# A change to a kernel

A Trainium2 kernel in raw Bass. Each change is traced through the code before it is run; then its result is given, and at the end why.

## The inputs

From the reference program:

~~~python
kernel_name = 'mk_gnn_preln_d4_gnn_r32_75fcd3'
~~~

The reference program's inputs, by name, type and shape:

~~~text
x: float32 [3125, 128]
src: int32 [100000]
dst: int32 [100000]
edge_type_16: int32 [100000]
edge_weight: float32 [100000]
L0_gnn_beta: float32 [1]
L0_gnn_eps: float32 [1]
L1_gnn_W1: float32 [128, 128]
L1_gnn_att_src1: float32 [4, 32]
L1_gnn_att_dst1: float32 [4, 32]
L1_gnn_b1: float32 [128]
L1_gnn_W2: float32 [128, 128]
L1_gnn_att_src2: float32 [4, 32]
L1_gnn_att_dst2: float32 [4, 32]
L1_gnn_b2: float32 [128]
L2_gnn_W: float32 [3, 128, 128]
L2_gnn_b: float32 [3, 128]
L2_gnn_gamma: float32 [3, 128]
L2_gnn_beta: float32 [3, 128]
L3_gnn_rel_weights: float32 [16, 128, 128]
L3_gnn_w_lin: float32 [128, 128]
L3_gnn_b_lin: float32 [128]
~~~

## The kernel

This version passes the check below. Parts that the changes do not touch are left out, as marked.

~~~python
from contextlib import ExitStack, contextmanager
import concourse.bass as bass
from concourse import mybir
FP32 = mybir.dt.float32
I32 = mybir.dt.int32
BF16 = mybir.dt.bfloat16
ALU = mybir.AluOpType
ACT = mybir.ActivationFunctionType
AX = mybir.AxisListType
P = 128
N_NODES, D = 3125, 128
N_EDGES = 100000
NT = -(-N_NODES // P)
NPAD = NT * P
LAST_ROWS = N_NODES - (NT - 1) * P
NC_ = -(-N_EDGES // P)
FULL_CHUNKS = N_EDGES // P
TAIL = N_EDGES - FULL_CHUNKS * P
CB = -(-NC_ // P)
NPAIRS = NC_ + NT - 1
G = 4
R = 4
U = R * G
B = 8
BITS = 12
BIT = 2.0 ** 50
ITERS = -(-NPAIRS // U)
NPP = CB * P
NPAIRS_PAD = ITERS * U
HEADS, HC = 4, 32
GROW3 = D + 4 * HEADS
N_RELS = 16
EPS = 1e-5
BIG = 2.0 ** 100
PAD_NODE = NPAD - 1
FAR = 1 << 20
NCELLS = NT * NT
NCH = -(-(NC_ + NCELLS) // P) * P
BB = 8
RING = 2 * BB
SELECT = 20
NOWHERE = 1 << 20
WIDE = 5
SEGS = NT // WIDE
BUFS = 2
ROOM = 6
SPOTS = 16
class Chain:
    def __init__(self, eng, sem, base=0):
        self.eng, self.sem, self.n, self.base = eng, sem, 0, base
    def __call__(self, ins):
        self.n += 1
        ins.then_inc(self.sem, 1)
        self.eng.wait_ge(self.sem, self.base + self.n)
@contextmanager
def phase(nc):
    sems = []
    with ExitStack() as ctx:
        def give_back():
            for s in sems:
                nc.sync.sem_clear(s)
                nc.release_semaphore(s)
        ctx.callback(give_back)
        def sb(name, shape, dt=FP32):
            return ctx.enter_context(nc.sbuf_tensor(f"{name}_{nc.next_id()}", shape, dt))
        def ps(name, shape, dt=FP32):
            return ctx.enter_context(nc.psum_tensor(f"{name}_{nc.next_id()}", shape, dt))
        def sem(name, for_pool_dma=False):
# ... lines 69 to 77 left out
def at(i, n=1):
    return bass.ds(i, n)
def setup(nc, a, m):
    with phase(nc) as (sb, ps, sem, block_):
        raw = [sb(f"raw{k}", [P, CB, P], I32) for k in range(3)]
        w_raw = sb("w_raw", [P, CB, P])
        rec = sb("rec", [P, CB, 4, P])
        ev = sb("ev", [P, CB, P])
        bit, bits = sb("bit", [P, CB, P], I32), sb("bits", [P, BITS, CB, P], BF16)
        values = sb("values", [P, 3, CB, P], BF16)
        rec_pair = sb("rec_pair", [P, CB, 4 * P])
        ends = sb("ends", [1, NC_ - 1], I32)
        end_tile = sb("end_tile", [1, NC_ - 1], I32)
# ... lines 91 to 94 left out
        chunk_i = sb("chunk_i", [P, CB], I32)
# ... lines 96 to 98 left out
        tile_i = sb("tile_i", [P, CB], I32)
        scratch = m.h[:, :, :].rearrange("p t f -> p (t f)")
        tile_all_i = sb("tile_all_i", [P, NPP], I32)
        tile_first = scratch[0:1, NPP:2 * NPP]
        keys_all, below = scratch[:, 2 * NPP:2 * NPP + NC_ - 1], sb("below", [P, NC_ - 1])
        tile_row = sb("tile_row", [1, NPP], I32)
        hi_i = sb("hi_i", [P, NPP], I32)
# ... lines 106 to 110 left out
        word, near, own = sb("word", [1, 1 + NPP // G]), sb("near", [1, NPP // G]), sb("own", [1, NPP // G])
        lo_i, lo_b, lo_ready = sb("lo_i", [P, CB, P], I32), sb("lo_b", [P, CB, P], BF16), sem("lo_ready")
# ... lines 113 to 118 left out
        def _(pool):
            kw = dict(allow_small_or_imprecise_dtypes=True)
            nc.gpsimd.iota(m.iota[:, :], [[1, P]], 0, 0, **kw).then_inc(made, 1)
            nc.gpsimd.iota(m.pcol[:, :], [[0, 1]], 0, 1, **kw).then_inc(made, 1)
            nc.gpsimd.iota(jcol[:, :], [[P, CB]], 0, 1, **kw).then_inc(made, 1)
            nc.gpsimd.iota(chunk_no[:, :], [[1, NC_ - 1]], 0, 0, **kw).then_inc(made, 1)
# ... lines 125 to 130 left out
            for b in range(CB):
                pool.indirect_dma_start(rec_pair[:, b, :], None, m.rec_dram[:, :],
                                        bass.IndirectOffsetOnAxis(ap=chunk_i[:, b:b + 1], axis=0)).then_inc(recs_in, 16)
        @block.sync
        def _(sp):
# ... lines 136 to 148 left out
            sp.dma_start(m.rec_dram.rearrange("(b c) k -> c b k", c=P), rec[:, :, :, :].rearrange("p b k e -> p b (k e)")).then_inc(stored, 16)
# ... lines 150 to 155 left out
            for dram, tile, n in ((m.bits_dram, bits, BITS), (m.values_dram, values, 3)):
                for k in range(n):
                    sp.dma_start(dram[k, :].rearrange("(b c e) -> c b e", c=P, e=P), tile[:, k, :, :]).then_inc(stored, 16)
# ... lines 159 to 162 left out
        def _(dve):
# ... lines 164 to 171 left out
            v.tensor_scalar(m.ident[:, :], m.iota[:, :], m.pcol[:, 0:1], None, ALU.is_equal)
# ... lines 173 to 179 left out
            step(v.tensor_copy(rec[:, :, 0, :], raw[0][:, :, :]))
            step(v.tensor_copy(rec[:, :, 1, :], raw[1][:, :, :]))
            step(v.tensor_copy(rec[:, :, 2, :], w_raw[:, :, :]))
            step(v.tensor_copy(rec[:, :, 3, :], raw[2][:, :, :]))
            step(v.tensor_scalar(ev[:, :, :], w_raw[:, :, :], m.beta[:, 0:1], None, ALU.mult))
            v.scalar_tensor_tensor(rec[:, :, 3, :], rec[:, :, 3, :], float(NPAD), rec[:, :, 0, :], ALU.mult, ALU.add).then_inc(rec_ready, 1)
# ... lines 186 to 189 left out
            step(v.tensor_tensor(tile_f[:, :], jcol[:, :], chunk_f[:, :], ALU.subtract))
            step(v.tensor_scalar(tile_128[:, :], tile_f[:, :], float(P), None, ALU.mult))
            step(v.tensor_scalar(tile_cap[:, :], tile_f[:, :], float(NT - 1), None, ALU.min))
# ... lines 193 to 200 left out
            for k in range(1, G):
                step(v.tensor_tensor(own[:, :], tile_first[:, k::G], tile_first[:, 0::G], ALU.subtract))
# ... lines 203 to 205 left out
            step(v.tensor_scalar(own[:, :], tile_first[:, 0::G], float(D), None, ALU.mult))
# ... lines 207 to 213 left out
            for b in range(CB):
                last = v.tensor_scalar(rec_pair[:, b, P:2 * P], rec_pair[:, b, P:2 * P], tile_128[:, b:b + 1], None, ALU.subtract)
# ... lines 216 to 235 left out
            step(v.scalar_tensor_tensor(m.lo_col[:, :], m.hi_col[:, :], -float(P), m.src_col[:, :], ALU.mult, ALU.add))
        @block.tensor
        def _(pe):
            pe.wait_ge(local, 1)
            pe.wait_ge(rec_ready, 1)
            for b in range(CB):
# ... lines 242 to 248 left out
                nc.tensor.transpose(psum[:, 1, 0, :], rec[:, b, 0, :], m.ident[:, :])
                nc.tensor.transpose(psum[:, 1, 1, :], ev[:, b, :], m.ident[:, :]).then_inc(turned, 1)
def source_softmax(nc, m):
    blocks = -(-NC_ // B)
    blocks += blocks % 2
    assert blocks * B <= NPP
    W2 = 2 * NT
    with phase(nc) as (sb, ps, sem, block_):
# ... lines 257 to 264 left out
        moved = sb("moved", [P, 2, B, 3 * NT])
# ... lines 266 to 280 left out
        hi_pair_i, hi_pair = sb("hi_pair_i", [P, NPAIRS_PAD], I32), sb("hi_pair", [P, NPAIRS_PAD])
# ... lines 282 to 290 left out
        def _(pool):
            sort_edges(nc, m, pool, moved_on)
            pool.wait_ge(table_out, 16)
            for j in range(EARLY * LOAD):
                pool.indirect_dma_start(early_row(m, j), None, m.l0_dram[:, :],
                                        bass.IndirectOffsetOnAxis(ap=m.src_pair[:, j:j + 1], axis=0)).then_inc(ahead, 16)
# ... lines 297 to 322 left out
        def _(dve):
# ... lines 324 to 331 left out
            def place(n, b):
                v.tensor_tensor(onehot[:, b, :, :], mid(m.iota[:, :], B), bc(m.lo_col[:, at(n * B, B)], P), ALU.is_equal)
            def begin(n, b):
                cols = at(n * B, B)
                v.tensor_tensor(hi1[:, b, :, :], mid(m.iota[:, 0:NT], B), bc(m.hi_col[:, cols], NT), ALU.is_equal)
# ... lines 337 to 339 left out
                v.tensor_tensor(below[:, b, :], m.ev_col[:, cols], mx[:, b, :], ALU.subtract).then_inc(gap1, 1)
            def complete(n, b):
                dve.wait_ge(exp1, n + 1)
                v.reciprocal(per_mate[:, b, :], mates[:, b, :]).then_inc(shared, 1)
                v.tensor_copy(moved[:, b, :, W2:], hi1[:, b, :, :])
                dve.wait_ge(shared, n * 2 + 1)
                v.tensor_tensor(share[:, b, :], mx[:, b, :], per_mate[:, b, :], ALU.mult).then_inc(shared, 1)
                v.tensor_tensor(moved[:, b, :, 0:NT], hi1[:, b, :, :], bc(ex[:, b, :], NT), ALU.mult)
                dve.wait_ge(shared, n * 2 + 2)
                v.tensor_tensor(moved[:, b, :, NT:W2], hi1[:, b, :, :], bc(share[:, b, :], NT), ALU.mult).then_inc(ready, 1)
            place(0, 0)
            begin(0, 0)
            complete(0, 0)
            place(1, 1)
            begin(1, 1)
            for blk in range(blocks):
# ... lines 356 to 367 left out
                v.tensor_tensor(gap[:, 0:B, :], chunk_max[:, :, :], mid(new_max[:, :], B), ALU.subtract)
                v.tensor_tensor(gap[:, B, :], m.seg_max[:, :], new_max[:, :], ALU.subtract).then_inc(gap2, 1)
                if blk + 2 < blocks:
                    place(blk + 2, b)
# ... lines 372 to 395 left out
            for n in range(rounds):
# ... lines 397 to 402 left out
                v.tensor_tensor(of_tile[:, n % 2, :, :], mid(m.iota[:, 0:NT], B), bc(hi_pair[:, n * B:(n + 1) * B], NT), ALU.is_equal).then_inc(high, 1)
# ... lines 404 to 408 left out
            v.tensor_tensor(top_pair[:, :], m.ev_pair[:, 0:NPAIRS_PAD], top_pair[:, :], ALU.subtract).then_inc(lowered, 1)
# ... lines 410 to 428 left out
        def _(pe):
# ... lines 430 to 439 left out
            def move(n, b):
                pe.wait_ge(ready, n + 1)
                for u in range(B):
                    last = nc.tensor.matmul(psum[:, b, u, 0:3 * NT], onehot[:, b, u, :], moved[:, b, u, :], start=True, stop=True)
# ... lines 444 to 457 left out
                    last = nc.tensor.matmul(psum[:, n % 2, u, 0:3 * NT], turned[:, n % 2, u * P:(u + 1) * P],
                                            max_parts[:, :, :].rearrange("p k t -> p (k t)"), start=True, stop=True)
                last.then_inc(told, 1)
HEAD = 64
def cells(nc, m):
    KB = NCH // P
    with phase(nc) as (sb, ps, sem, block_):
        tile_all_i, tile_all = sb("tile_all_i", [P, NPP], I32), sb("tile_all", [P, NPP])
        tile_col_i, tile_col = sb("tile_col_i", [P, CB], I32), sb("tile_col", [P, CB])
        later, later_b = sb("later", [P, P]), sb("later_b", [P, P], BF16)
        ones, ones_b = sb("ones", [P, P]), sb("ones_b", [P, 1], BF16)
        of_tile = sb("of_tile", [P, CB, NT], BF16)
        tile_of = sb("tile_of", [P, NPP])
        before = sb("before", [P, CB * (CB + 1) // 2, P], BF16)
        hi_i, hi, inside, lo = sb("hi_i", [P, NPP], I32), sb("hi", [P, NPP]), sb("inside", [P, NPP]), sb("lo", [P, NPP])
        strip = sb("strip", [P, NPP, NT], BF16)
        counts = sb("counts", [P, CB, NT], BF16)
        size, size_i, chunks, upto, base, turned = (sb("size", [NT, NT]), sb("size_i", [NT, NT], I32), sb("chunks", [NT, NT]),
                                                    sb("upto", [NT, NT]), sb("base", [NT, NT]), sb("turned", [NT, NT]))
        end, end_i = sb("end", [NT, SEGS]), sb("end_i", [NT, SEGS], I32)
        spread_base = sb("spread_base", [NT, NT, NT])
        first = sb("first", [P, CB, NT])
        row = [r.rearrange("p t f -> p (t f)")[0:1, 0:P * NT] for r in (m.acc[:, :, :], m.acc2[:, :, :])]
        prod = sb("prod", [P, 2, SELECT * NT])
        slot, slot_i, chunk_of = tile_all, hi_i, lo
        kcol = sb("kcol", [P, KB])
        cell = sb("cell", [P, KB])
        scratch = m.h[:, :, :].rearrange("p t f -> p (t f)")
        below = scratch[:, 0:NCELLS]
        number = sb("number", [P, KB], I32)
        row_tile, quarter, within = (sb(n, [P, KB]) for n in ("row_tile", "quarter", "within"))
        codes, code_row = sb("codes", [P, 2, KB]), sb("code_row", [1, NCH])
        need = sb("need", [1, NCH // G])
        word = sb("word", [1, NCH // G])
        total, var, sq = sb("total", [P, NT]), sb("var", [P, NT]), sb("sq", [P, 2, D])
        centred, measured, bent = sem("centred"), sem("measured"), sem("bent")
        placed, var_ready, root, n2, root2, scattered = sem("placed"), sem("var_ready"), sem("root"), sem("n2"), sem("root2"), sem("scattered", True)
        empty = sb("empty", [P, NCH * 3 // 4])[:, :]
        psum = ps("rank", [P, 8, 512])
        tiles_in, numbered, split, totalled, counted, sized, summed, based, spread, offs, taken, ranked, select, d_ = (
            sem(n) for n in ("tiles_in", "numbered", "split", "totalled", "counted", "sized", "summed", "based", "spread", "offs",
                             "taken", "ranked", "select", "d"))
        first_ready, first_out, cell_ready, cell_out, cells_in, blank, blanked, flipped, ends_ready, ends_out, ends_in = (
            sem(n) for n in ("first_ready", "first_out", "cell_ready", "cell_out", "cells_in", "blank", "blanked", "flipped",
                             "ends_ready", "ends_out", "ends_in"))
        row_in = [sem("row_in0"), sem("row_in1")]
        block = block_()
        groups = [range(j, min(j + SELECT, P * b + P)) for b in range(CB) for j in range(P * b, P * b + P, SELECT)]
        per_block = -(-P // SELECT)
        @block.gpsimd
        def _(pool):
            nc.gpsimd.iota(kcol[:, :], [[P, KB]], 0, 1, allow_small_or_imprecise_dtypes=True).then_inc(numbered, 1)
            nc.gpsimd.memset(empty, 1000.0).then_inc(blank, 1)
            pool.wait_ge(blanked, 64)
            pool.wait_ge(placed, 1)
            for j in range(HEAD):
                pool.indirect_dma_start(m.cells_dram[:, :], bass.IndirectOffsetOnAxis(ap=m.place[:, j:j + 1], axis=0), m.rec[:, j, :], None,
                                        bounds_check=P * NCH - 1, oob_is_err=False).then_inc(scattered, 16)
            pool.wait_ge(scattered, 16 * HEAD)
        @block.sync
        def _(sp):
            with nc.allow_non_contiguous_dma(reason="one number a pair"):
                sp.dma_start(tile_col_i[:, :], m.tile_dram.rearrange("(b p) -> p b", p=P)).then_inc(tiles_in, 16)
            sp.dma_start(tile_all_i[:, :], m.tile_dram.rearrange("(o j) -> o j", o=1).to_broadcast([P, NPP])).then_inc(tiles_in, 16)
            sp.wait_ge(blank, 1)
            for k in range(4):
                sp.dma_start(m.cells_dram.rearrange("(q p k) c -> q p (k c)", q=4, p=P)[k], empty).then_inc(blanked, 16)
            sp.wait_ge(first_ready, 1)
            sp.dma_start(m.first_dram.rearrange("(b p) t -> p b t", p=P), first[:, :, :]).then_inc(first_out, 16)
            sp.wait_ge(first_out, 16)
            for b in range(2):
                sp.dma_start(row[b % 2], m.first_dram[b * P:(b + 1) * P, :].rearrange("(o p) t -> o (p t)", o=1)).then_inc(row_in[b % 2], 16)
            sp.wait_ge(cell_ready, 1)
            with nc.allow_non_contiguous_dma(reason="one number a chunk"):
                for k in range(2):
                    sp.dma_start(m.cell_dram[k].rearrange("(b p) -> p b", p=P), codes[:, k, :]).then_inc(cell_out, 16)
            sp.wait_ge(cell_out, 32)
            sp.dma_start(code_row[:, :], m.cell_dram[0].rearrange("(o n) -> o n", o=1)).then_inc(cells_in, 16)
            with nc.allow_non_contiguous_dma(reason="one number of four"):
                sp.dma_start(need[:, :], m.cell_dram[1].rearrange("(o n g) -> o n g", o=1, g=G)[:, :, G - 1]).then_inc(cells_in, 16)
            for b in range(2, CB):
                sp.wait_ge(ranked, per_block * (b - 1))
                sp.dma_start(row[b % 2], m.first_dram[b * P:(b + 1) * P, :].rearrange("(o p) t -> o (p t)", o=1)).then_inc(row_in[b % 2], 16)
            sp.wait_ge(ends_ready, 1)
            with nc.allow_non_contiguous_dma(reason="one number a tile"):
                sp.dma_start(m.ends_dram.rearrange("(p g) -> p g", g=SEGS), end_i[:, :]).then_inc(ends_out, 16)
            sp.wait_ge(ends_out, 16)
            sp.dma_start(m.ends_row[:, :], m.ends_dram.rearrange("(o t) -> o t", o=1)).then_inc(ends_in, 16)
            sp.wait_ge(blanked, 64)
            sp.wait_ge(ends_in, 16)
        @block.vector
        def _(dve):
            v = nc.vector
            step = Chain(dve, d_)
            step(v.memset(ones[:, :], 1.0))
            step(v.memset(ones_b[:, :], 1.0))
            step(v.tensor_scalar(later[:, :], m.iota[:, :], m.pcol[:, 0:1], None, ALU.is_gt))
# ... lines 555 to 558 left out
            step(v.scalar_tensor_tensor(m.rec[:, :, 0], hi[:, 0:NPAIRS_PAD], -float(P), lo[:, 0:NPAIRS_PAD], ALU.mult, ALU.add))
            step(v.tensor_copy(m.rec[:, :, 1], m.loc_pair[:, 0:NPAIRS_PAD]))
            step(v.tensor_copy(m.rec[:, :, 2], m.w_pair[:, 0:NPAIRS_PAD]))
            step(v.tensor_scalar(inside[:, :], m.loc_pair[:, :], 0.0, None, ALU.is_ge))
            step(v.scalar_tensor_tensor(inside[:, :], m.loc_pair[:, :], float(P), inside[:, :], ALU.is_lt, ALU.mult))
            step(v.scalar_tensor_tensor(hi[:, :], hi[:, :], 1.0, inside[:, :], ALU.add, ALU.mult))
            step(v.tensor_scalar(hi[:, :], hi[:, :], -1.0, None, ALU.add))
            v.tensor_tensor(strip[:, :, :], mid(m.iota[:, 0:NT], NPP), bc(hi[:, :], NT), ALU.is_equal).then_inc(split, 1)
# ... lines 567 to 569 left out
            for b in range(CB):
                step(v.tensor_scalar(of_tile[:, b, :], m.iota[:, 0:NT], tile_col[:, b:b + 1], None, ALU.is_equal))
# ... lines 572 to 580 left out
            step(v.tensor_scalar(size[:, :], psum[0:NT, 1, 0:NT], float(P - 1), None, ALU.add))
# ... lines 582 to 587 left out
            step(v.tensor_tensor(base[:, :], upto[:, :], chunks[:, :], ALU.subtract))
            step(v.tensor_tensor(base[:, :], base[:, :], psum[0:NT, 2, 0:1].to_broadcast([NT, NT]), ALU.add))
            step(v.tensor_copy(end[:, 0:SEGS - 1], base[:, WIDE::WIDE]))
            step(v.tensor_tensor(end[:, SEGS - 1:], base[:, NT - 1:NT], chunks[:, NT - 1:NT], ALU.add))
# ... lines 592 to 594 left out
            v.tensor_scalar(turned[:, :], psum[0:NT, 2, NT:2 * NT], float(P), None, ALU.mult).then_inc(based, 1)
            dve.wait_ge(offs, 1)
            v.tensor_copy(first[:, :, :], psum[:, 3, 0:CB * NT].rearrange("p (b t) -> p b t", t=NT)).then_inc(first_ready, 1)
            dve.wait_ge(numbered, 1)
            dve.wait_ge(spread, 1)
            pieces = psum[:, 4:6, :].rearrange("p b n -> p (b n)")[:, 0:NCELLS]
            for b in range(KB):
                step(v.tensor_scalar(below, pieces, kcol[:, b:b + 1], None, ALU.is_le, ALU.add, accum_out=cell[:, b:b + 1]))
            step(v.tensor_scalar(cell[:, :], cell[:, :], -1.0, None, ALU.add))
            step(v.tensor_copy(number[:, :], cell[:, :]))
            step(v.tensor_scalar(number[:, :], number[:, :], 41, None, ALU.mult))
            step(v.tensor_scalar(number[:, :], number[:, :], 10, None, ALU.arith_shift_right))
            step(v.tensor_copy(row_tile[:, :], number[:, :]))
            step(v.scalar_tensor_tensor(within[:, :], row_tile[:, :], -float(NT), cell[:, :], ALU.mult, ALU.add))
            step(v.tensor_copy(number[:, :], within[:, :]))
            step(v.tensor_scalar(number[:, :], number[:, :], 205, None, ALU.mult))
            step(v.tensor_scalar(number[:, :], number[:, :], 10, None, ALU.arith_shift_right))
            step(v.tensor_copy(quarter[:, :], number[:, :]))
            step(v.scalar_tensor_tensor(within[:, :], quarter[:, :], -float(WIDE), within[:, :], ALU.mult, ALU.add))
            step(v.scalar_tensor_tensor(quarter[:, :], row_tile[:, :], float(SEGS), quarter[:, :], ALU.mult, ALU.add))
            step(v.tensor_scalar(codes[:, 1, :], quarter[:, :], 1.0, None, ALU.add))
            step(v.tensor_copy(number[:, :], quarter[:, :]))
            step(v.tensor_scalar(number[:, :], number[:, :], BUFS - 1, None, ALU.bitwise_and))
            step(v.tensor_copy(quarter[:, :], number[:, :]))
            v.scalar_tensor_tensor(codes[:, 0, :], quarter[:, :], float(ROOM), within[:, :], ALU.mult, ALU.add).then_inc(cell_ready, 1)
            def settle(b):
                cols, last = slice(b * P, (b + 1) * P), min((b + 1) * P, NPAIRS_PAD)
                step(v.tensor_copy(slot_i[:, cols], slot[:, cols]))
                step(v.tensor_copy(slot[:, cols], slot_i[:, cols]))
                step(v.tensor_scalar(slot_i[:, cols], slot_i[:, cols], 7, None, ALU.arith_shift_right))
                step(v.tensor_copy(chunk_of[:, cols], slot_i[:, cols]))
                step(v.scalar_tensor_tensor(slot[:, cols], chunk_of[:, cols], -float(P), slot[:, cols], ALU.mult, ALU.add))
                step(v.scalar_tensor_tensor(slot[:, cols], slot[:, cols], float(NCH), chunk_of[:, cols], ALU.mult, ALU.add))
                step(v.tensor_scalar(slot[:, cols], slot[:, cols], -float(NOWHERE), None, ALU.add))
                step(v.tensor_tensor(slot[:, cols], slot[:, cols], inside[:, cols], ALU.mult))
                step(v.tensor_scalar(slot[:, cols], slot[:, cols], float(NOWHERE), None, ALU.add))
                v.tensor_copy(m.place[:, b * P:last], slot[:, b * P:last]).then_inc(placed, 1)
            for g, js in enumerate(groups):
                cols, n = slice(js[0], js[-1] + 1), len(js)
                dve.wait_ge(ranked, g + 1)
                v.tensor_tensor(prod[:, g % 2, 0:n * NT], psum[:, 6 + g % 2, 0:n * NT],
                                strip[:, cols, :].rearrange("p j t -> p (j t)"), ALU.mult).then_inc(taken, 1)
                dve.wait_ge(taken, g + 1)
                v.tensor_reduce(slot[:, cols], prod[:, g % 2, 0:n * NT].rearrange("p (j t) -> p j t", t=NT), AX.X, ALU.add).then_inc(select, 1)
                if g % per_block == per_block - 1:
                    dve.wait_ge(select, g + 1)
                    settle(g // per_block)
                if g == 3:
                    step(v.tensor_reduce(total[:, :], m.x[:, :, :], AX.X, ALU.add))
                    step(v.tensor_scalar(total[:, :], total[:, :], 1.0 / D, None, ALU.mult))
                if g == 9:
                    v.tensor_tensor(m.h[:, :, :], m.x[:, :, :], bc(total[:, :], D), ALU.subtract).then_inc(centred, 1)
                if g == 18:
                    dve.wait_ge(measured, NT)
                    v.tensor_scalar(var[:, :], var[:, :], 1.0 / D, EPS, ALU.mult, ALU.add).then_inc(var_ready, 1)
                if g == 20:
                    dve.wait_ge(root, 1)
                    step(v.reciprocal(var[:, :], var[:, :]))
                    step(v.tensor_tensor(m.h[:, :, :], m.h[:, :, :], bc(var[:, :], D), ALU.mult))
                if g == 23:
                    v.tensor_scalar(m.h[:, :, :], m.h[:, :, :], 0.0, None, ALU.max).then_inc(bent, 1)
                if g == 32:
# ... lines 657 to 661 left out
                if 36 <= g < 36 + G:
                    c = g - 36
                    step(v.scalar_tensor_tensor(word[:, :], code_row[:, c::G], float(SPOTS) ** c, word[:, :], ALU.mult, ALU.add))
                if g == 43:
                    step(v.scalar_tensor_tensor(word[:, :], need[:, :], float(SPOTS) ** G, word[:, :], ALU.mult, ALU.add))
# ... lines 667 to 698 left out
            pe.wait_ge(based, 2)
            for b in range(CB):
                out = psum[:, 3, b * NT:(b + 1) * NT]
                for c in range(b + 1):
                    nc.tensor.matmul(out, before[:, b * (b + 1) // 2 + c, :], counts[:, c, :], start=c == 0, stop=False)
                last = nc.tensor.matmul(out, tile_of[0:NT, b * P:(b + 1) * P], turned[:, :], start=False, stop=True)
            last.then_inc(offs, 1)
            flat = spread_base[:, :, :].rearrange("p a b -> p (a b)")
            nc.tensor.matmul(psum[:, 4, :], ones[0:NT, :], flat[:, 0:512], start=True, stop=True)
            nc.tensor.matmul(psum[:, 5, 0:NCELLS - 512], ones[0:NT, :], flat[:, 512:], start=True, stop=True).then_inc(spread, 1)
            for g, js in enumerate(groups):
                b, n = g // per_block, len(js)
                if g >= 2:
                    pe.wait_ge(taken, g - 1)
                out = psum[:, 6 + g % 2, 0:n * NT]
                nc.tensor.matmul(out, later_b[:, :], strip[:, js[0]:js[-1] + 1, :].rearrange("p j t -> p (j t)"), start=True, stop=False)
                pe.wait_ge(row_in[b % 2], 16 * (b // 2 + 1))
                at0 = (js[0] - b * P) * NT
                last = nc.tensor.matmul(out, ones[0:1, :], row[b % 2][:, at0:at0 + n * NT], start=False, stop=True).then_inc(ranked, 1)
def sort_edges(nc, m, pool, moved):
    done = HEAD // G
    for gi in range(done, ITERS * R):
        g = gi % R
        if gi >= done + R:
            pool.wait_ge(moved[g], 16 * G * ((gi - done) // R))
        for j in range(gi * G, gi * G + G):
            pool.indirect_dma_start(m.cells_dram[:, :], bass.IndirectOffsetOnAxis(ap=m.place[:, j:j + 1], axis=0), m.rec[:, j, :], None,
                                    bounds_check=P * NCH - 1, oob_is_err=False).then_inc(moved[g], 16)
LOAD = 12
EARLY = 2
PER_LOAD = LOAD // G
LOADS = 8
GROUPS = NPAIRS_PAD // G
TURNS = NCH // BB
STAGES = 4
LATER = 16
GROUP_AT = [LATER + g * (TURNS - LATER) // GROUPS for g in range(GROUPS)]
def early_row(m, j):
    return m.acc[:, :, :].rearrange("p t f -> p (t f)")[:, j * D:(j + 1) * D]
def dense_and_l0(nc, m):
    LAST = NT * SEGS
    groups_of = [[g for g in range(GROUPS) if GROUP_AT[g] == n] for n in range(TURNS)]
    with phase(nc) as (sb, ps, sem, block_):
        rec = sb("rec", [P, NCH, 3])
        from_, to = sb("from", [P, 2, BB, P]), sb("to", [P, 2, BB, 2, P])
        stage = sb("stage", [P, STAGES, 2, WIDE, P])
        clean, zeros_b = sb("clean", [P, 2 * WIDE, 2, P]), sb("zeros_b", [P, 512], BF16)
        total = ps("total", [P, 8 * 512])
        spots = total[:, :].rearrange("p (s n) -> p s n", n=2 * P)
        onehot = sb("onehot", [P, U, P])
        acc = m.acc2[:, :, :].rearrange("p t f -> p (t f)")
        ring = [m.acc[:, :, :].rearrange("p t f -> p (t f)")[:, k * LOAD * D:(k + 1) * LOAD * D].rearrange("p (u f) -> p u f", f=D) for k in range(EARLY)]
        ring += [sb(f"ring{k}", [P, LOAD, D])[:, :, :] for k in range(LOADS - EARLY)]
        rec_in, cleared, from_hot, hot, to_hot, summed, evicted, freed = (
            sem(n) for n in ("rec_in", "cleared", "from_hot", "hot", "to_hot", "summed", "evicted", "freed"))
        stored = [sem(f"stored{k}") for k in range(STAGES)]
        fetched = [sem(f"fetched{k}", True) for k in range(LOADS)]
        placed, gathered, added = (sem(n) for n in ("placed", "gathered", "added"))
        block = block_()
        def fetched_row(j):
            return ring[j // LOAD % LOADS][:, j % LOAD, :]
        def window(g):
            return total[:, (6 + g % 2) * 512:(7 + g % 2) * 512]
        def clean_for(q):
            own = q // SEGS - q % SEGS * WIDE
            first = WIDE - 1 - own if 0 <= own < WIDE else WIDE
            return clean[:, first:first + WIDE, :, :].rearrange("p o k d -> p (o k d)")
        @block.gpsimd
        def _(pool):
            for q in range(EARLY, NPAIRS_PAD // LOAD):
                if q >= LOADS:
                    pool.wait_ge(gathered, (q - LOADS + 1) * PER_LOAD)
                for j in range(q * LOAD, q * LOAD + LOAD):
                    pool.indirect_dma_start(fetched_row(j), None, m.l0_dram[:, :],
                                            bass.IndirectOffsetOnAxis(ap=m.src_pair[:, j:j + 1], axis=0)).then_inc(fetched[q % LOADS], 16)
        @block.sync
        def _(sp):
            sp.dma_start(rec[:, :, :], m.cells_dram.rearrange("(p k) c -> p k c", p=P)).then_inc(rec_in, 16)
            for q in range(LAST):
                t, g = q // SEGS, q % SEGS
                sp.wait_ge(evicted, q + 1)
                sp.dma_start(m.ac_dram[t][:, :, g * WIDE * P:(g + 1) * WIDE * P],
                             stage[:, q % STAGES, :, :, :].rearrange("p k o d -> p k (o d)")).then_inc(stored[q % STAGES], 16)
            for k in range(STAGES):
                sp.wait_ge(stored[k], 16 * ((LAST + STAGES - 1 - k) // STAGES))
        @block.scalar
        def _(act):
            act.wait_ge(cleared, 4)
            for q in range(LAST):
                full = spots[:, q % BUFS * ROOM:q % BUFS * ROOM + WIDE, :]
                if q < LAST - 1:
                    end = act.value_load(m.ends_row[0:1, q:q + 1], min_val=1, max_val=NCH)
                    act.wait_ge(summed, end)
                    act.nop(nofuse=True)
                else:
                    act.wait_ge(summed, NCH)
                if q >= STAGES:
                    act.wait_ge(stored[q % STAGES], 16 * (q // STAGES))
                nc.scalar.activation(stage[:, q % STAGES, :, :, :].rearrange("p k o d -> p o k d"),
                                     full.rearrange("p o (k d) -> p o k d", k=2), ACT.Copy).then_inc(evicted, 1)
                act.wait_ge(evicted, q + 1)
                nc.scalar.activation(full.rearrange("p o n -> p (o n)"), clean_for(q + BUFS), ACT.Copy).then_inc(freed, 1)
        @block.vector
        def _(dve):
            v = nc.vector
            def mark(k, hots=()):
                b, cols = k // 2 % 2, slice(k * G, (k + 1) * G)
                half = slice(k % 2 * G, (k % 2 + 1) * G)
                v.tensor_tensor(to[:, b, half, 1, :], mid(m.iota[:, :], G), bc(rec[:, cols, 1], P), ALU.is_equal).then_inc(hot, 1)
                place(hots[0:1])
                v.tensor_tensor(from_[:, b, half, :], mid(m.iota[:, :], G), bc(rec[:, cols, 0], P), ALU.is_equal).then_inc(from_hot, 1)
                place(hots[1:2])
                dve.wait_ge(hot, k + 1)
                v.tensor_tensor(to[:, b, half, 0, :], to[:, b, half, 1, :], bc(rec[:, cols, 2], P), ALU.mult).then_inc(to_hot, 1)
                place(hots[2:])
            def place(js):
                for j in js:
# ... lines 816 to 818 left out
                    last = v.tensor_scalar(onehot[:, j % U, :], m.iota[:, :], m.loc_pair[:, j:j + 1], m.share_pair[:, j:j + 1], ALU.is_equal, ALU.mult)
# ... lines 820 to 837 left out
            dve.wait_ge(rec_in, 16)
            for k in range(4):
                mark(k)
            for n in range(TURNS):
# ... lines 842 to 850 left out
                else:
                    place(hots)
# ... lines 853 to 855 left out
        def _(pe):
# ... lines 857 to 864 left out
            for n in range(TURNS):
# ... lines 866 to 885 left out
                for g in groups_of[n]:
                    near, low = nears[g // 2], 6 * (g % 2)
                    if g % PER_LOAD == 0:
                        q = g // PER_LOAD
                        if q >= EARLY:
                            pe.wait_ge(fetched[q % LOADS], 16 * LOAD * (q // LOADS + (q % LOADS >= EARLY)))
# ... lines 892 to 904 left out
def layernorm_relu(nc, m, out):
    with phase(nc) as (sb, ps, sem, block_):
        total, var = sb("total", [P, NT]), sb("var", [P, NT])
        sq = sb("sq", [P, NT, D])
        d_, var_ready, root = sem("d"), sem("var_ready"), sem("root")
        block = block_()
        @block.vector
        def _(dve):
            v = nc.vector
            step = Chain(dve, d_)
            step(v.tensor_reduce(total[:, :], m.x[:, :, :], AX.X, ALU.add))
            step(v.tensor_scalar(total[:, :], total[:, :], 1.0 / D, None, ALU.mult))
            step(v.tensor_tensor(out[:, :, 0:D], m.x[:, :, :], bc(total[:, :], D), ALU.subtract))
            step(v.tensor_tensor(sq[:, :, :], out[:, :, 0:D], out[:, :, 0:D], ALU.mult))
            step(v.tensor_reduce(var[:, :], sq[:, :, :], AX.X, ALU.add))
            v.tensor_scalar(var[:, :], var[:, :], 1.0 / D, EPS, ALU.mult, ALU.add).then_inc(var_ready, 1)
            dve.wait_ge(root, 1)
            step(v.reciprocal(var[:, :], var[:, :]))
            step(v.tensor_tensor(out[:, :, 0:D], out[:, :, 0:D], bc(var[:, :], D), ALU.mult))
            step(v.tensor_scalar(out[:, :, 0:D], out[:, :, 0:D], 0.0, None, ALU.max))
        @block.scalar
        def _(act):
            act.wait_ge(var_ready, 1)
            nc.scalar.activation(var[:, :], var[:, :], ACT.Sqrt).then_inc(root, 1)
def tile_times(pe, word, k, scale):
    down = P.bit_length() - scale.bit_length()
    return pe.snap((word >> (5 * k + down)) & (31 * scale), min_val=0, max_val=31 * scale)
AHEAD = 16
SLOTS = AHEAD * G
def relation_sum(nc, m):
    groups = [range(j, min(j + G, NPAIRS)) for j in range(0, NPAIRS, G)]
    with phase(nc) as (sb, ps, sem, block_):
        ring = sb("ring", [P, SLOTS, D])
        onehot = sb("onehot", [P, U, P])
        zeros = sb("zeros", [P, 512])
        total = ps("total", [P, 8 * 512])
        fetched = [sem(f"fetched{k}", True) for k in range(AHEAD)]
        cleared, hot, summed, closed, d_ = (sem(n) for n in ("cleared", "hot", "summed", "closed", "d"))
        block = block_()
        @block.gpsimd
        def _(pool):
            for q, js in enumerate(groups):
                if q >= AHEAD:
                    pool.wait_ge(summed, q - AHEAD + 1)
                for j in js:
                    pool.indirect_dma_start(ring[:, j % SLOTS, :], None, m.rel_dram[:, :],
                                            bass.IndirectOffsetOnAxis(ap=m.rel_pair[:, j:j + 1], axis=0)).then_inc(fetched[q % AHEAD], 16)
        @block.vector
        def _(dve):
            v = nc.vector
            v.memset(zeros[:, :], 0.0).then_inc(cleared, 1)
            for gi, js in enumerate(groups):
                if gi >= R:
                    dve.wait_ge(summed, gi - R + 1)
                for j in js:
                    last = v.tensor_scalar(onehot[:, j % U, :], m.iota[:, :], m.loc_pair[:, j:j + 1], None, ALU.is_equal)
                last.then_inc(hot, 1)
            step = Chain(dve, d_)
            dve.wait_ge(closed, 1)
            for b in range(7):
                tiles = slice(4 * b, min(4 * b + 4, NT))
                n = min(4 * b + 4, NT) - 4 * b
                step(v.tensor_copy(m.acc[:, tiles, 0:D], total[:, b * 512:b * 512 + n * D].rearrange("p (t f) -> p t f", f=D)))
        @block.tensor
        def _(pe):
            pe.wait_ge(cleared, 1)
            for b in range(7):
                nc.tensor.matmul(total[:, b * 512:(b + 1) * 512], zeros[:, 0:P], zeros[:, :], start=True, stop=False)
            for gi, js in enumerate(groups):
                word = pe.value_load(m.word_row[0:1, gi + 1:gi + 2])
                pe.wait_ge(fetched[gi % AHEAD], 16 * (G * (gi // AHEAD) + len(js)))
                pe.wait_ge(hot, gi + 1)
                for k, j in enumerate(js):
                    col = tile_times(pe, word, k, D)
                    last = nc.tensor.matmul(total[:, at(col, D)], onehot[:, j % U, :], ring[:, j % SLOTS, :], start=False, stop=False, skip_group_check=True)
# ... lines 980 to 983 left out
def split3(dve, step, v, x, parts, rest, back):
    step(v.tensor_copy(rest, x))
    for k, part in enumerate(parts):
        step(v.tensor_copy(part, rest))
        step(v.tensor_copy(back, part))
        if k < 2:
            step(v.tensor_tensor(rest, rest, back, ALU.subtract))
# ... lines 991 to 1049 left out
def gat_layer(nc, m, weight, att_src, att_dst, bias, first):
    blocks = [slice(k * 512, min(k * 512 + 512, NPAD)) for k in range(7)]
    acc, acc2, h = (r.rearrange("p t f -> p (t f)") for r in (m.acc[:, :, :], m.acc2[:, :, :], m.h[:, :, :]))
    with phase(nc) as (sb0, ps0, sem0, block0):
# ... lines 1054 to 1058 left out
        with phase(nc) as (sb, ps, sem, block_):
# ... lines 1060 to 1073 left out
            def _(dve):
                v = nc.vector
                step = Chain(dve, d_)
                for k in range(HEADS):
                    step(v.tensor_scalar(low[:, k:k + 1], m.pcol[:, :], float(k * HC), None, ALU.is_ge))
                    step(v.tensor_scalar(high[:, k:k + 1], m.pcol[:, :], float((k + 1) * HC), None, ALU.is_lt))
# ... lines 1080 to 1116 left out
        with phase(nc) as (sb, ps, sem, block_):
# ... lines 1118 to 1125 left out
            turn = [ps(f"turn{k}", [P, 1024], BF16) for k in range(2)]
# ... lines 1127 to 1159 left out
            def _(pe):
# ... lines 1161 to 1165 left out
                for T in range(NT):
                    if first:
                        pe.wait_ge(marked, T + 1)
                        for s in range(STEPS):
# ... lines 1170 to 1172 left out
                            for q in range(SPAN):
                                t = s * SPAN + q
                                last = nc.tensor.transpose(turn[n % 2][:, q * P:(q + 1) * P], there[:, T % 2, t * P:(t + 1) * P], ident_b[:, :])
# ... lines 1176 to 1181 left out
            def _(act):
# ... lines 1183 to 1193 left out
                for T in range(NT):
                    if first:
# ... lines 1196 to 1198 left out
                        for s in range(STEPS):
                            n = T * STEPS + s
                            act.wait_ge(turned, n + 1)
                            nc.scalar.activation(mask[T % 2][:, s * SPAN * P:(s + 1) * SPAN * P], turn[n % 2][:, 0:SPAN * P], ACT.Identity,
# ... lines 1203 to 1232 left out
def gat_sums(nc, m, hw, a_src, b_row, top, att_rep, hwT):
# ... lines 1234 to 1237 left out
    with phase(nc) as (sb, ps, sem, block_):
# ... lines 1239 to 1325 left out
        def _(dve):
            v = nc.vector
            def turn(j, kk):
# ... lines 1329 to 1355 left out
            turn(0, 0)
            turn(0, 1)
            peak(0)
            peak(1)
            for n in range(last_unit):
# ... lines 1361 to 1379 left out
                if i + 1 < len(parts):
                    if u == 18:
                        turn(i + 1, 0)
                    if u == 24:
                        turn(i + 1, 1)
# ... lines 1385 to 1454 left out
def dinv_along(nc, m):
    with phase(nc) as (sb, ps, sem, block_):
# ... lines 1457 to 1462 left out
        def _(dve):
# ... lines 1464 to 1470 left out
            step(v.tensor_tensor(safe[:, :], safe[:, :], pos[:, :], ALU.subtract))
# ... lines 1472 to 1491 left out
def gcn_layer(nc, m, l, weight, b, gamma, beta):
    with phase(nc) as (sb, ps, sem, block_):
# ... lines 1494 to 1538 left out
        def _(dve):
# ... lines 1540 to 1555 left out
            step(v.tensor_scalar(hT, lastT, mv[:, 0:1], scale[:, 0:1], ALU.subtract, ALU.mult))
# ... lines 1557 to 1614 left out
        @block.scalar
        def _(act):
            act.wait_ge(ready, 1)
            nc.scalar.activation(m.acc[:, :, 0:D], m.acc[:, :, 0:D], ACT.Tanh).then_inc(tanhed, 1)
class Memory:
    pass
def gnn_kernel(nc, a, out_dram, stop=99):
    m = Memory()
    with ExitStack() as ctx:
        def sb(name, shape, dt=FP32):
            return ctx.enter_context(nc.sbuf_tensor(name, shape, dt))
        m.iota, m.ident = sb("iota", [P, P]), sb("ident", [P, P])
        m.pcol = sb("pcol", [P, 1])
        m.beta, m.eps1 = sb("beta", [P, 1]), sb("eps1", [P, 1])
        m.x, m.h = sb("x", [P, NT, D]), sb("h", [P, NT, D])
        m.acc, m.acc2 = sb("acc", [P, NT, D]), sb("acc2", [P, NT, GROW3])
        m.dinv, m.cnt_inv, m.deg, m.cnt = (sb(n, [P, NT]) for n in ("dinv", "cnt_inv", "deg", "cnt"))
        m.rel_pair, m.loc_pair = sb("rel_pair", [P, NPP], I32), sb("loc_pair", [P, NPP])
        m.word_row = sb("word_row", [1, 1 + NPP // G], I32)
        def dram(name, shape, dt=FP32):
            return nc.dram_tensor(name, shape, dt, kind="Internal").ap()
        m.rec_dram = dram("rec_dram", [NPP, 4 * P])
        m.bits_dram, m.values_dram = dram("bits_dram", [BITS, NPP * P], BF16), dram("values_dram", [3, NPP * P], BF16)
        m.l0_dram, m.lo_dram = dram("l0_dram", [NPAD, D]), dram("lo_dram", [NPP * P], BF16)
        m.rel_dram = dram("rel_dram", [N_RELS * NPAD, D])
        m.first_dram, m.cell_dram = dram("first_dram", [NPP, NT]), dram("cell_dram", [2, NCH])
        m.cells_dram, m.ends_dram = dram("cells_dram", [P * NCH, 3]), dram("ends_dram", [NT * SEGS], I32)
        m.ac_dram = dram("ac_dram", [NT, P, 2, NPAD])
        m.mask_dram = dram("mask_dram", [NT, P, NPAD], BF16)
        m.tile_dram = dram("tile_dram", [NPP], I32)
        with ExitStack() as tables:
            m.spot_row, m.ends_row = (tables.enter_context(nc.sbuf_tensor(n, [1, k], I32)) for n, k in (
                ("spot_row", NCH // G), ("ends_row", NT * SEGS)))
            m.near_row, m.base_row = (tables.enter_context(nc.sbuf_tensor(n, [1, k], I32)) for n, k in (
                ("near_row", NPP // G // 2), ("base_row", NPP // G)))
            m.src_pair = tables.enter_context(nc.sbuf_tensor("src_pair", [P, NPP], I32))
            m.share_pair = tables.enter_context(nc.sbuf_tensor("share_pair", [P, NPAIRS_PAD], FP32))
            with ExitStack() as early:
                def sb0(name, shape, dt=FP32):
                    return early.enter_context(nc.sbuf_tensor(name, shape, dt))
                m.src_col, m.ev_col, m.hi_col, m.lo_col = (sb0(n, [P, NPP]) for n in ("src_col", "ev_col", "hi_col", "lo_col"))
                m.ev_pair, m.w_pair = sb0("ev_pair", [P, NPP]), sb0("w_pair", [P, NPP])
                m.seg_max, m.seg_sum, m.norm = sb0("seg_max", [P, NT]), sb0("seg_sum", [P, NT]), sb0("norm", [P, NT])
                setup(nc, a, m)
                m.rec, m.place = sb0("rec", [P, NPAIRS_PAD, 3]), sb0("place", [P, NPAIRS_PAD], I32)
                cells(nc, m)
                source_softmax(nc, m)
            dense_and_l0(nc, m)
            l0_finish(nc, m)
        m.hT = sb("hT", [P, NPAD])
        if stop > 1:
            with ExitStack() as middle:
                def sb1(name, shape):
                    return middle.enter_context(nc.sbuf_tensor(name, shape, FP32))
# ... lines 1669 to 1709 left out
~~~

## The check

Each version is built for the chip and then run in the instruction-level simulator with its race detector on. The run must end, and the outputs must be finite and agree with the reference within bounds. A version can fail by a data race, a semaphore race, a deadlock, NaN or inf, wrong values, a read of memory that it has not written, or a refusal by the build. The simulator fills memory that was never written with NaN and refuses most reads of bytes that still belong to an earlier tile.

## Change 1, to the kernel above

~~~diff
--- before.py
+++ after.py
@@ -931,6 +931,7 @@
     return pe.snap((word >> (5 * k + down)) & (31 * scale), min_val=0, max_val=31 * scale)
 AHEAD = 16
 SLOTS = AHEAD * G
+IN_FLIGHT = 2
 def relation_sum(nc, m):
     groups = [range(j, min(j + G, NPAIRS)) for j in range(0, NPAIRS, G)]
     with phase(nc) as (sb, ps, sem, block_):
@@ -947,6 +948,9 @@
                 if q >= AHEAD:
                     pool.wait_ge(summed, q - AHEAD + 1)
                 for j in js:
+                    if j >= IN_FLIGHT:
+                        early, turn = (j - IN_FLIGHT) // G % AHEAD, (j - IN_FLIGHT) // SLOTS
+                        pool.wait_ge(fetched[early], 16 * (G * turn + (j - IN_FLIGHT) % G + 1))
                     pool.indirect_dma_start(ring[:, j % SLOTS, :], None, m.rel_dram[:, :],
                                             bass.IndirectOffsetOnAxis(ap=m.rel_pair[:, j:j + 1], axis=0)).then_inc(fetched[q % AHEAD], 16)
         @block.vector
~~~

### Trace

1. The diff has two hunks. The first adds the constant `IN_FLIGHT = 2`. The second adds, in the `relation_sum` pool block, a `pool.wait_ge(fetched[early], ...)` before every indirect load with `j >= 2`. It touches the sixteen `fetched` semaphores; the ring, the one-hots and the PSUM banks keep their accesses.

2. Names and sizes. `NC_` = ceil(100000/128) = 782 and `NT` = 25, so `NPAIRS` = 806. Groups of `G` = 4 give 202 groups, the last holding j = 804 and 805. `SLOTS` = 64. `early` and `turn` are Python integers, and `turn` collides with no name printed in this function. `IN_FLIGHT` is defined at module level before use. A wait on Pool is already used here for `summed`, so the form is legal.

3. Does the index name the semaphore that load j-2 raises? Load i belongs to group i // 4 and raises `fetched[i // 4 % 16]`. For j = 2: i = 0, `early` = 0, `turn` = 0, threshold 16. For j = 66: i = 64, `early` = 0, `turn` = 1, threshold 16*(4+0+1) = 80. For j = 805: i = 803, group 200, `early` = 8, `turn` = 12, threshold 16*(48+3+1) = 832. Each threshold equals the total of increments up to and including load i on its semaphore. The arithmetic is right if loads finish in issue order.

4. Can Pool stop for ever? Before load j, Pool waits only for increments of load j-2 and its predecessors on that semaphore, all already issued. At j = 64 it first waits `summed` >= 1, which needs group 0 (j = 0..3), complete without later loads. The last PE wait is 16*(4*12+2) = 800 on `fetched[9]`, reached by 50 loads. No cycle forms.

5. Ring data: slot `j % SLOTS` is rewritten only after `pool.wait_ge(summed, q - AHEAD + 1)`, unchanged. PE still reads a group after `pe.wait_ge(fetched[gi % AHEAD], 16 * (G * (gi // AHEAD) + len(js)))`, the full total of everything issued on that semaphore up to then, since the next round's loads need `summed` from this group. That wait has one meaning, and no data access depends on the new one.

6. Is the new wait equally unambiguous? First trip, j = 2: load 0 has been issued with `fetched[0]` += 16, load 1 also with `fetched[0]` += 16, and nothing held load 1 back. Then Pool waits `fetched[0]` >= 16. Both loads are outstanding on the same semaphore, so load 1's increments alone, or some of each, can meet the 16. The Trainium skill's DMA page says the 16 increments come from engines that finish independently, that nothing orders DMAs across the 16 engines, and that two DMAs in flight on one semaphore let a wait for the earlier one pass on the later one's completions. Issue from one Pool queue therefore gives no completion order.

7. Other trips. j = 3: threshold 32 on `fetched[0]`, with loads 0, 1 and 2 issued (48 possible), so again a partial total. j = 4: threshold 48 with 64 issued. j = 5: threshold 64, all four loads of group 0, unambiguous; load 4 is on `fetched[1]`. j = 6: threshold 16 on `fetched[1]` with loads 4 and 5 issued, ambiguous once more. In the middle, j = 66: threshold 80 on `fetched[0]`, loads 64 and 65 both raising it from 64. Three of each four waits have this form.

8. Does another line order the pair? Between loads 0 and 1 there is neither wait nor semaphore change, since `if j >= IN_FLIGHT` skips both. The printed waits on shared DMA semaphores elsewhere take full totals: `scattered` at 16*HEAD, `cell_out` at 32, `moved[g]` at 16*G per turn, and alternating buffers have separate `row_in` semaphores. Thus the partial threshold is new to these lines.

9. Weighing: data accesses, indices and values survive, and progress is assured. The standing fault is the wait at j = 2 on `fetched[0]` >= 16, which increments of either of two unordered loads can satisfy. It exists on every schedule and is met at the first use of the new wait. The forecast is a semaphore race; the remaining doubt is whether the detector treats loads of one Pool queue as finishing in order.

Verdict before the run: it fails with a semaphore race (chance of passing: 12 in 100).

### Result

The version failed with a semaphore race.

~~~text
SemaphoreRace: Pool (I-65656) waits for semaphore $228 fetched0_65624 >= 16, which can be met by Pool (I-65650) (incremented it to 16) and also by Pool (I-65653) (incremented it to 32): on hardware the wait may pass after either.
~~~

## Trying a fix

Step 6 found this fault: I-65650 is likely load 0 and I-65653 load 1, both raising fetched0 before the j = 2 wait for 16. The repair must make Pool count every increment already issued on the awaited semaphore, here and at step 7's trips.

~~~diff
--- before.py
+++ after.py
@@ -949,7 +949,7 @@
                     pool.wait_ge(summed, q - AHEAD + 1)
                 for j in js:
-                    if j >= IN_FLIGHT:
-                        early, turn = (j - IN_FLIGHT) // G % AHEAD, (j - IN_FLIGHT) // SLOTS
-                        pool.wait_ge(fetched[early], 16 * (G * turn + (j - IN_FLIGHT) % G + 1))
+                    if j > 0 and j % IN_FLIGHT == 0:
+                        early, turn = (j - 1) // G % AHEAD, (j - 1) // SLOTS
+                        pool.wait_ge(fetched[early], 16 * (G * turn + (j - 1) % G + 1))
                     pool.indirect_dma_start(ring[:, j % SLOTS, :], None, m.rel_dram[:, :],
                                             bass.IndirectOffsetOnAxis(ap=m.rel_pair[:, j:j + 1], axis=0)).then_inc(fetched[q % AHEAD], 16)
~~~

Pool now waits before even loads only, for 32 at j = 2, 64 at j = 4 and 96 at j = 66, each the full total issued. Two divides G, so a pair shares one semaphore, and later increments follow the wait. At most two loads stay outstanding, though the next pair starts only after both land. PE's thresholds and the slot reuse stand, and no cycle forms. A second hidden fault seems unlikely. Chance of passing: 94 in 100.

The patched version passed the check.

The pass confirms that a wait for both loads of a pair is unambiguous to the detector; the patched version was not run on a chip. The patch cures the fault and keeps the limit of two, but orders more than needed: an even load now waits for both predecessors, so the sliding overlap of load j with load j-1 is given up at even j. No printed line of `relation_sum` raises `summed`; what the trace and the try say of slot reuse and progress rests there on lines left out, which neither diff touches.

## Why change 1 failed

The deciding rule is in the message, and the Trainium skill's DMA page supports it: the engines that carry a DMA finish independently, so a partial count on a semaphore shared by DMAs in flight does not tell which of them landed. Before the change Pool had no such wait, and PE took whole groups, with the next round on that semaphore held back by `summed`.

On a chip the added wait could pass early, but that only loosens the throttle: ring reads and rewrites keep their own full waits, so the code shows no wrong data there. Not run on a chip.

The trace in hindsight. The forecast of a semaphore race was right, and steps 6 and 7 decided it; their counts hold. The failing result settles the doubt left in step 9: the detector does not treat loads of one Pool queue as finishing in order. Step 3's arithmetic holds too, under the condition it states, which step 6 then refused. The pass of the patched version agrees with step 7: the kind of wait it called unambiguous at j = 5, a full total, is the kind the patch uses throughout.

To carry over. When a change adds a wait on a DMA semaphore at a partial count, list every DMA that can raise that semaphore before the wait has passed. If an increment that the wait does not count is ordered neither after the wait nor after the increments that it counts, different DMAs can meet the wait.
